# A change to a kernel

A Trainium2 kernel in raw Bass for eight cores. Each change is traced through the code before it is run; then its result is given, and at the end why.

## The inputs

From the reference program:

~~~python
kernel_name = 'mk_decoder_preln_d1_seqx_r4_9e0da5'
~~~

The reference program's inputs, by name, type and shape, before any split over the cores:

~~~text
x: float32 [32, 128, 256]
ctx_1024: float32 [32, 128, 256]
L0_attn_time_decay: float32 [256]
L0_attn_time_first: float32 [256]
L0_attn_time_mix_k: float32 [1, 1, 256]
L0_attn_time_mix_v: float32 [1, 1, 256]
L0_attn_time_mix_r: float32 [1, 1, 256]
L0_attn_W_key: float32 [256, 256]
L0_attn_W_value: float32 [256, 256]
L0_attn_W_receptance: float32 [256, 256]
L0_attn_W_output: float32 [256, 256]
L0_xattn_Wi: float32 [256, 256]
L0_xattn_bi: float32 [256]
L0_xattn_Wg: float32 [256, 256]
L0_xattn_bg: float32 [256]
L0_xattn_A: float32 [256, 256]
L0_xattn_Bm: float32 [256, 256]
L0_xattn_Wo: float32 [256, 256]
L0_xattn_bo: float32 [256]
L0_xattn_decay: float32 [1, 16, 1]
L0_ffn_w_gate: float32 [1024, 256]
L0_ffn_w_up: float32 [1024, 256]
L0_ffn_w_down: float32 [256, 1024]
~~~

## The kernel

This version passes the check below. Parts that the changes do not touch are left out, as marked.

~~~python
from collections import namedtuple
from contextlib import ExitStack
import concourse.bass as bass
from concourse import mybir
F32 = mybir.dt.float32
F16 = mybir.dt.float16
BF16 = mybir.dt.bfloat16
ALU = mybir.AluOpType
ACT = mybir.ActivationFunctionType
AX = mybir.AxisListType
CORES = 8
BATCH, T, D = 32, 128, 256
B = BATCH // CORES
INNER = 1024
P = 128
H = D // P
# ... lines 17 to 21 left out
LN_EPS = 1e-5
# ... lines 23 to 31 left out
TOKMAX = SMAX * B
Chunk = namedtuple("Chunk", "c p steps n first end seg set")
def make_chunks():
    out, t, seen = [], 0, {}
    for c, s in enumerate(STEPS):
        k = seen.get(s, 0)
        seen[s] = k + 1
        out.append(Chunk(c, c % 2, s, s * B, t, t + s, s + 1, (s, k % 2)))
        t += s
    return out
CHUNKS = make_chunks()
FIRST, SECOND, LAST = CHUNKS[0], CHUNKS[1], CHUNKS[-1]
SETS = sorted({s.set for s in CHUNKS})
# ... lines 45 to 58 left out
RING_STEPS = sorted([fill_step(j) for j in range(RING_READY, GROUPS)] + [keep_step(j) for j in range(GROUPS)]
                    + [s.end for s in CHUNKS[:-1]])
def ring_done(g):
    return 1 + RING_READY + sum(at <= g for at in RING_STEPS)
COLS = ["decay_rate", "first", "mix_k", "mix_v", "mix_r", "bi", "bg", "retain"]
def wait(eng, sem, value):
    if value > 0:
        eng.wait_ge(sem, value)
def run(step, start, pre, post, late, once, end):
    for piece, *part in start:
        piece(*part)
    for g in range(T):
        if step is not None:
            step(CHUNKS[[s.end > g for s in CHUNKS].index(True)], g)
# ... lines 73 to 75 left out
        for s in CHUNKS[:-1]:
            for at, piece, *part in (late if s.c == NCH - 2 else post):
                if s.end + at == g:
                    piece(s, *part)
        for s in CHUNKS[1:]:
# ... lines 81 to 83 left out
    for piece, *part in end:
# ... lines 85 to 93 left out
def decoder_layer(nc, x_d, ctx_d, cols_d, wk_d, wv_d, wr_d, wo_d, wi_d, wg_d, a_d, bm_d, wx_d,
                  bo_d, gate_d, up_d, down_d, out_d):
    with ExitStack() as ctx:
        def sb(name, shape, dt=F32):
            return ctx.enter_context(nc.sbuf_tensor(name, shape, dt))
        def sem(name):
            return ctx.enter_context(nc.semaphore(name))
        def sems(*names):
            return [sem(n) for n in names]
# ... lines 103 to 107 left out
        ps_a = bank("ps_a")
        ps_x = bank("ps_x")
        ps_f = bank("ps_f")
        ps_gu = pair(bank, "ps_gu")
        ps_ring = bank("ps_ring")
        cols = sb("cols", [P, len(COLS), H])
        wk, wv, wr, wo, wi, wg, wx = (sb(n, [P, H, D]) for n in ("wk", "wv", "wr", "wo", "wi", "wg", "wx"))
        w_now, w_before = ([sb(f"{n}{i}", [P, H, D]) for i in range(3)] for n in ("w_now", "w_before"))
        unmix = sb("unmix", [P, 3, H])
# ... lines 117 to 127 left out
        nhalf, eps = sb("nhalf", [P, 1]), sb("eps", [P, 1])
        magic, magic16, nmagic16 = (sb(n, [P, 1]) for n in ("magic", "magic16", "nmagic16"))
        wdec, nfirst, bgh = sb("wdec", [P, H]), sb("nfirst", [P, H]), sb("bgh", [P, H])
        def seg_tile(name, s):
            return sb(f"{name}_{s[0]}_{s[1]}", [P, H, B, s[0] + 1])
        def step_tile(name, s):
            return sb(f"{name}_{s[0]}_{s[1]}", [P, H, B, s[0]])
        dec_seg = {n: sb(f"dec_seg{n}", [P, H, B, n + 1]) for n in sorted(set(STEPS))}
        kseg, vseg, oseg, aseg, bseg, bvseg, pseg, qseg = (
            {s: seg_tile(n, s) for s in SETS}
            for n in ("kseg", "vseg", "oseg", "aseg", "bseg", "bvseg", "pseg", "qseg"))
        taur1 = step_tile("taur1", FIRST.set)
        dif = [{s: step_tile(f"dif{i}", s) for s in SETS} for i in range(3)]
        taur, ratio, fp, fq, den, rec, num, numg = (
            {s: step_tile(n, s) for s in SETS} for n in ("taur", "ratio", "fp", "fq", "den", "rec", "num", "numg"))
        cin = sb("cin", [P, H, B, T])
        ret_dec = {n: sb(f"ret_dec{n}", [P, H, B, n + 1]) for n in sorted(set(STEPS))}
        cseg, rseg = ({s: seg_tile(n, s) for s in SETS} for n in ("cseg", "rseg"))
        xin = sb("xin", [P, NCH, D])
        x2bo = sb("x2bo", [P, NCH, D])
        xn1, x2, xn2, x3, xc3, ot = (pair(sb, n, [P, D]) for n in ("xn1", "x2", "xn2", "x3", "xc3", "ot"))
# ... lines 149 to 154 stand in the diff
        xqm, xqT = pair(sb, "xqm", [P, D], F16), pair(sb, "xqT", [P, H, P], BF16)
        am3, amc, ramc, qs, sgh, hsc = (pair(sb, n, [P, 1]) for n in ("am3", "amc", "ramc", "qs", "sgh", "hsc"))
        th = pair(sb, "th", [P, UW])
        eg = pair(sb, "eg", [P, UW])
        idle = sb("idle", [P, 1])
        eg_last = sb("eg_last", [P, UNITS, UW])
        hid, hqm = sb("hid", [P, INNER]), sb("hqm", [P, INNER], F16)
        amh, amax, rmax, qh = (sb(n, [P, w]) for n, w in (("amh", UNITS), ("amax", 1), ("rmax", 1), ("qh", 1)))
# ... lines 163 to 165 left out
        ld_small, ld_ctx, ld_bo = sems("ld_small", "ld_ctx", "ld_bo")
        stored = [sem(f"stored{c}") for c in range(NCH)]
        ld_w = {n: sem(f"ld_{n}") for n in ("wk", "wv", "wr", "wo", "wi", "wg", "a", "bm", "wx")}
        ld_ffn = sems("ld_gate", "ld_up", "ld_down")
        zeroed, s_const, s_ident16, s_exp_w, s_cols, s_wdec, s_seg = sems(
            "zeroed", "s_const", "s_ident16", "s_exp_w", "s_cols", "s_wdec", "s_seg")
        s_warm, s_retdec = sem("s_warm"), sem("s_retdec")
        s_sgh, s_hsc, s_dq = sems("s_sgh", "s_hsc", "s_dq")
        s_ab, s_prep, s_ahi, s_alo = sems("s_ab", "s_prep", "s_ahi", "s_alo")
        s_wsum, s_wtot, s_wmean, s_wscale, s_wround, s_wclip, s_wq = sems(
            "s_wsum", "s_wtot", "s_wmean", "s_wscale", "s_wround", "s_wclip", "s_wq")
# ... lines 177 to 182 stand in the diff
        s_dif = sems("s_dif_decay", "s_dif_key", "s_dif_bonus")
        s_kvr = sems("s_k", "s_v", "s_r")
        s_o, s_exp, s_q, s_p, s_bv, carried_o = sems("s_o", "s_exp", "s_q", "s_p", "s_bv", "carried_o")
        carried_q, carried_p, carried_r = sems("carried_q", "carried_p", "carried_r")
        s_fq, s_den, s_rec, s_fp, s_num, s_numg, s_y = sems("s_fq", "s_den", "s_rec", "s_fp", "s_num", "s_numg", "s_y")
        pe_att, s_x2, s_x2bo, pe_xn2T = sems("pe_att", "s_x2", "s_x2bo", "pe_xn2T")
        s_csq, s_retr, s_ret, pe_inp, s_inp, pe_gate, s_tau, s_ginp = sems(
            "s_csq", "s_retr", "s_ret", "pe_inp", "s_inp", "pe_gate", "s_tau", "s_ginp")
        s_hi, s_lo, pe_rec, s_state = sems("s_hi", "s_lo", "pe_rec", "s_state")
        s_ring = sem("s_ring")
        s_taur1, s_silu = sems("s_taur1", "s_silu")
        pe_wx, s_x3, s_am3, s_amc, s_ramc, s_qs, s_xqm, pe_xqT, s_xqT = sems(
            "pe_wx", "s_x3", "s_am3", "s_amc", "s_ramc", "s_qs", "s_xqm", "pe_xqT", "s_xqT")
        pe_gu, s_th, s_eg, s_h, s_amh, s_amax, s_hmax, s_rmax, s_qh = sems(
            "pe_gu", "s_th", "s_eg", "s_h", "s_amh", "s_amax", "s_hmax", "s_rmax", "s_qh")
        pe_hqT, pe_dn, s_out = sems("pe_hqT", "pe_dn", "s_out")
# ... lines 199 to 201 left out
        def hb(t):
            return t.rearrange("p h b t -> p (h b) t")
        def flat(t):
            return t[:].rearrange("p h b t -> p (h b t)")
        def by_tb(t):
            return t.rearrange("p h b t -> p h t b")
        def tokens(t, s):
            return t[:, :, 0:s.n].rearrange("p h (t b) -> p h t b", b=B)
        def halves(ps, s):
            return ps[:, 0:H * s.n].rearrange("p (h n) -> p h n", h=H)
        def kvr_bank(s, i):
            return (ps_a, ps_f, ps_gu[0])[i] if s.c == 0 else ps_a
        def triples(first, n):
            a = first % RING * B * H * 3
            return ps_ring[:, a:a + n * B * H * 3].rearrange("p (b h i) -> p b h i", h=H, i=3)
        def spare_bank(g):
            return ps_rec[1 - CHUNKS[[s.end > g for s in CHUNKS].index(True)].p]
        def hidden_bank(s, u):
            return (*ps_gu, ps_a, ps_x)[u] if s is LAST else ps_gu[u % 2]
        def as_hbt(ps, s):
            return ps[:, 0:H * s.n].rearrange("p (h t b) -> p h b t", h=H, t=s.steps)
        def recs(chunks):
            return (len(REC_PARTS) - 1) * (chunks - 1) + 1 if chunks else 0
        def difference(eng, s, m):
            wait(eng, s_o, s.c + 1)
            before, now = hb(oseg[s.set][:, :, :, 0:s.steps]), hb(oseg[s.set][:, :, :, 1:s.seg])
            k = hb(kseg[s.set][:, :, :, 1:s.seg])
            a, b = ((before, now), (k, now), (before, k))[m]
            eng.tensor_tensor(hb(dif[m][s.set][:]), a, b, ALU.subtract).then_inc(s_dif[m], 1)
        def numerator(eng, s):
# ... lines 232 to 237 stand in the diff
            eng.tensor_tensor(tokens(yT[s.p], s), by_tb(numg[s.set][:]), by_tb(rec[s.set][:]),
                               ALU.mult).then_inc(s_y, 1)
        def normalise(eng, s, k, src, dst):
            n = s.n
            wait(eng, s_rs[k], s.c + 1)
            eng.tensor_scalar(dst, src, mv[k][s.p][0:n, 0:1], rs[k][s.p][0:n, 0:1], ALU.subtract, ALU.mult)\
                .then_inc(s_xn[k], 1)
        def norm1(eng, s):
            normalise(eng, s, 0, xin[0:s.n, s.c, :], xn1[s.p][0:s.n])
        def norm2(eng, s):
            normalise(eng, s, 1, x2[s.p][0:s.n], xn2[s.p][0:s.n])
        def gated_inp(eng, s):
            wait(eng, s_tau, s.c + 1)
            w = slice(0, s.n)
            eng.tensor_tensor(ginp[s.p][:, :, w], tau[s.p][:, :, w], inp[s.p][:, :, w], ALU.mult).then_inc(s_ginp, 1)
        def centre3(eng, s):
            wait(eng, s_mv[2], s.c + 1)
            eng.tensor_scalar(xc3[s.p][0:s.n], x3[s.p][0:s.n], mv[2][s.p][0:s.n, 0:1], None, ALU.subtract)\
                .then_inc(s_xn[2], 1)
        block = ctx.enter_context(nc.Block())
        @block.sync
        def _(sp):
            def load_x(s):
                sp.dma_start(xin[0:s.n, s.c, :], x_d[s.first * B:s.end * B]).then_inc(ld_x[s.c], 16)
            def weight(name, t, src):
# ... lines 263 to 272 stand in the diff
            weight("bm", ab, bm_d)
            sp.dma_start(bo[:], bo_d).then_inc(ld_bo, 16)
            weight("wi", wi, wi_d)
            weight("wg", wg, wg_d)
            for m, src in enumerate((gate_d, up_d, down_d)):
                sp.dma_start(w_in[:, m, :], src).then_inc(ld_ffn[m], 16)
            weight("wx", wx, wx_d)
            for s in CHUNKS[2:]:
                load_x(s)
            for s in CHUNKS:
                sp.wait_ge(s_out, s.c + 1)
                sp.dma_start(out_d[s.first * B:s.end * B], ot[s.p][0:s.n, :]).then_inc(stored[s.c], 16)
            for s in CHUNKS:
                sp.wait_ge(stored[s.c], 16)
        @block.gpsimd
        def _(pool):
            pool.memset(ident[:], 0.0).then_inc(zeroed, 1)
            pool.memset(nhalf[:], -0.5)
            pool.memset(eps[:], LN_EPS)
# ... lines 292 to 294 left out
            pool.memset(xnT[:, :, 0:B], 0.0)
            first = CHUNKS[0].set
            pool.memset(kseg[first][:, :, :, 0:1], NEG)
            pool.memset(bseg[first][:, :, :, 0:1], 0.0)
            pool.memset(bvseg[first][:, :, :, 0:1], 0.0)
# ... lines 300 to 304 left out
            pool.wait_ge(zeroed, 1)
            pool.affine_select(out=ident[:], in_=ident[:], compare_op=ALU.not_equal, fill=1.0, base=0,
                               pattern=[[-1, P]], channel_multiplier=1).then_inc(s_const, 1)
            pool.wait_ge(s_const, 1)
            pool.tensor_scalar(ident16[:], ident[:], 1.0, 0.0, ALU.mult, ALU.add).then_inc(s_ident16, 1)
            def on_pool(piece):
                return lambda s, *part: piece(pool, s, *part)
            def denominator(s):
# ... lines 313 to 323 stand in the diff
                    pool.wait_ge(s_wscale, 1)
                wait(pool, s_amc, s.c + 1)
                pool.tensor_scalar(sgh[p][0:n], amc[p][0:n], w_127[0:n, 0:1], 2.0 if s is LAST else 1.0, ALU.mult,
                                   ALU.mult).then_inc(s_sgh, 1)
                wait(pool, s_sgh, s.c + 1)
                pool.tensor_scalar(hsc[p][0:n], amc[p][0:n], w_127[0:n, 1:2],
                                   1.0 if s is LAST else sgh[p][0:n, 0:1], ALU.mult, ALU.mult).then_inc(s_hsc, 1)
            def down_scale(s):
# ... lines 332 to 336 left out
            def mix_weights_r(now):
                if now:
                    pool.wait_ge(ld_small, 16)
                    pool.wait_ge(ld_w["wr"], 16)
                else:
                    pool.wait_ge(s_unmix, 1)
                dst, done = (w_now[2], s_w_now[2]) if now else (w_before[2], s_w_before[2])
                for h in range(H):
                    share = cols[:, 4, h:h + 1] if now else unmix[:, 2, h:h + 1]
                    last = pool.tensor_scalar(dst[:, h], wr[:, h], share, 0.0, ALU.mult, ALU.add)
                last.then_inc(done, 1)
            def carry(s, t_from, t_to, ready, done):
                if s.c + 1 == NCH:
                    return
                wait(pool, ready, s.c + 1)
                pool.tensor_copy(hb(t_to[CHUNKS[s.c + 1].set][:, :, :, 0:1]),
                                 hb(t_from[s.set][:, :, :, s.steps:s.seg])).then_inc(done, 1)
# ... lines 354 to 361 stand in the diff
                pool.tensor_tensor(hb(numg[s.set][:]), hb(taur1[:]), hb(num[s.set][:]), ALU.mult).then_inc(s_numg, 1)
            def residual_bias(s):
                if s.c == 0:
                    pool.wait_ge(ld_bo, 16)
                wait(pool, s_x2, s.c + 1)
                pool.tensor_tensor(x2bo[0:s.n, s.c], x2[s.p][0:s.n], bo[0:s.n], ALU.add).then_inc(s_x2bo, 1)
            def ternary(m, j):
                pool.wait_ge(s_wclip, WPIECES * m + j + 1)
                w = slice(j * WP, (j + 1) * WP)
# ... lines 371 to 377 stand in the diff
            ], pre=[
                (-49, rstd, 0), (-30, on_pool(difference), 0), (-29, on_pool(difference), 1),
                (-28, on_pool(difference), 2), (-25, weigh), (-25, denominator), (-21, on_pool(numerator)),
                (-18, on_pool(quotient)), (-13, rstd, 1), (-5, carry, pseg, bvseg, s_p, carried_p), (-4, residual_bias),
                (-3, carry, qseg, bseg, s_q, carried_q), (-3, carry, oseg, kseg, s_o, carried_o),
                (-3, carry, rseg, cseg, s_retr, carried_r),
                (-3, on_pool(gated_inp)),
            ], post=[(5, on_pool(centre3)), (6, rstd, 2), (9, gate_scales), (32, down_scale)],
                late=[(5, on_pool(centre3)), (6, rstd, 2), (9, gate_scales), (26, down_scale)],
                once=[(4, residual_bias, FIRST)]
                + weight_pieces(ternary, TERNARY_AT),
# ... lines 389 to 394 stand in the diff
            def step(s, g):
                k = g - s.first
                wait(act, pe_rec, g + 1)
                if g == 0 or g in RING_STEPS:
                    act.wait_ge(s_ring, ring_done(g))
                if g == T - 1:
                    state = states[s.p][:, :, k * B:(k + 1) * B]
                else:
                    state = triples(g + 1, 1)[:, :, :, 2].rearrange("p b h -> p h b")
                act.activation(state, halves(ps_rec[s.p], s)[:, :, k * B:(k + 1) * B], ACT.Tanh,
                               scale=1.0 / PRE_SCALE).then_inc(s_state, 1)
            def mix_weights_now(i):
                act.wait_ge(ld_w[("wk", "wv")[i]], 16)
                for h in range(H):
                    last = act.activation(w_now[i][:, h], (wk, wv)[i][:, h], ACT.Copy, scale=cols[:, 2 + i, h:h + 1])
                last.then_inc(s_w_now[i], 1)
            def denominator(s):
                wait(act, s_fq, s.c + 1)
                act.activation(den[s.set][:], fq[s.set][:], ACT.Copy, scale=2.0, bias=2.0).then_inc(s_den, 1)
            def square_ctx(s):
                if s.c == 0:
                    act.wait_ge(ld_ctx, 16)
                act.activation(hb(cseg[s.set][:, :, :, 1:s.seg]), hb(cin[:, :, :, s.first:s.end]), ACT.Square)\
# ... lines 418 to 423 stand in the diff
                wait(act, pe_kvr[0], s.c + 1)
                act.activation(kseg[s.set][:, :, :, 1:s.seg], as_hbt(kvr_bank(s, 0), s), ACT.Copy).then_inc(s_kvr[0], 1)
            def evac_v(s):
                wait(act, pe_kvr[1], s.c + 1)
                act.activation(vseg[s.set][:, :, :, 1:s.seg], as_hbt(kvr_bank(s, 1), s), ACT.Copy).then_inc(s_kvr[1], 1)
            def evac_r(s):
                wait(act, pe_kvr[2], s.c + 1)
                act.activation(taur[s.set][:], as_hbt(kvr_bank(s, 2), s), ACT.Tanh, scale=0.5).then_inc(s_kvr[2], 1)
            def one_more(s):
                wait(act, s_kvr[2], s.c + 1)
                act.activation(taur1[:], taur[s.set][:], ACT.Copy, bias=1.0).then_inc(s_taur1, 1)
            def exp_decay(s):
# ... lines 436 to 438 left out
                for h in range(H):
                    last = act.activation(aseg[s.set][:, h, :, 1:s.seg], dif[0][s.set][:, h], ACT.Exp,
                                          bias=wdec[:, h:h + 1])
                last.then_inc(s_exp, 1)
            def exp_key(s):
                wait(act, s_dif[1], s.c + 1)
                act.activation(hb(bseg[s.set][:, :, :, 1:s.seg]), hb(dif[1][s.set][:]), ACT.Exp).then_inc(s_exp, 1)
            def exp_bonus(s):
                wait(act, s_dif[2], s.c + 1)
                for h in range(H):
                    last = act.activation(ratio[s.set][:, h], dif[2][s.set][:, h], ACT.Exp, bias=nfirst[:, h:h + 1])
                last.then_inc(s_exp, 1)
            def evac_inp(s):
                wait(act, pe_inp, s.c + 1)
                for h in range(H):
                    last = act.activation(inp[s.p][:, h, 0:s.n], halves(ps_x, s)[:, h], ACT.Identity,
                                          bias=cols[:, 5, h:h + 1])
                last.then_inc(s_inp, 1)
            def evac_gate(s):
                wait(act, pe_gate, s.c + 1)
                for h in range(H):
                    last = act.activation(tau[s.p][:, h, 0:s.n], halves(ps_x, s)[:, h], ACT.Tanh,
# ... lines 461 to 477 left out
            def evac_xq(s):
                wait(act, pe_xqT, s.c + 1)
                act.activation(xqT[s.p][:, :, 0:s.n], halves(ps_f, s), ACT.Identity, bias=nmagic16[:, 0:1])\
# ... lines 481 to 494 left out
            def take_silu_table():
                act.activation(idle[:], nhalf[:], ACT.Silu)
# ... lines 497 to 500 left out
                act.activation(hqm[0:s.n, w], hid[0:s.n, w], ACT.Identity, scale=qh[0:s.n, 0:1],
                               bias=magic16[0:s.n, 0:1]).then_inc(s_hq[q], 1)
            def evac_hq(s, q):
                k = NK // HALVES
                wait(act, pe_hqT, HALVES * s.c + q + 1)
                wait(act, pe_dn, s.c)
                act.activation(hqT[:, k * q:k * (q + 1), 0:s.n],
# ... lines 508 to 515 stand in the diff
            ], pre=[
                (-47, evac_norm), (-33, evac_k), (-20, square_ctx), (-29, exp_decay), (-28, exp_key), (-27, exp_bonus), (-26, evac_v),
                (-21, evac_r), (-7, evac_inp), (-4, evac_gate),
            ], post=[
                (9, quantise_x), (11, evac_xq), (14, silu_tanh, 0), (15, silu_tanh, 1), (19, silu_tanh, 2),
                (26, silu_tanh, 3),
                (32, quantise_h, 0), (33, quantise_h, 1), (34, evac_hq, 0), (39, evac_hq, 1),
            ], late=[
                (9, quantise_x), (11, evac_xq), (14, silu_tanh, 0), (15, silu_tanh, 1), (19, silu_tanh, 2),
                (20, silu_tanh, 3), (26, quantise_h, 0), (27, quantise_h, 1), (28, evac_hq, 0), (29, evac_hq, 1),
            ], once=weight_pieces(weight_sum, SUM_AT, SUM_SCALAR) + weight_pieces(round_weights, ROUND_AT), end=[
# ... lines 527 to 529 left out
        def _(dve):
# ... lines 531 to 540 left out
            def step(s, g):
# ... lines 542 to 545 left out
                dve.scalar_tensor_tensor(out=gs_hi[q][:, :, :, 2],
                                         in0=tau[s.p][:, :, k * B:(k + 1) * B].rearrange("p h b -> p b h"), scalar=1.0,
                                         in1=triples(g, 1)[:, :, :, 2], op0=ALU.add, op1=ALU.mult).then_inc(s_hi, 1)
# ... lines 549 to 553 left out
            def fill(j):
                g = GROUP * j
                s = CHUNKS[[s.end > g for s in CHUNKS].index(True)]
                k = (g - s.first) * B
# ... lines 558 to 560 left out
                dve.tensor_scalar(triples(g, GROUP)[:, :, :, 1].rearrange("p b h -> p h b"),
                                  tau[s.p][:, :, k:k + GROUP * B], 1.0, None, ALU.add).then_inc(s_ring, 1)
            def keep(first, last):
                s = CHUNKS[[s.end >= first for s in CHUNKS].index(True)]
                n = last - first + 1
                k = (first - 1 - s.first) * B
                dve.tensor_copy(states[s.p][:, :, k:k + n * B],
                                triples(first, n)[:, :, :, 2].rearrange("p b h -> p h b")).then_inc(s_ring, 1)
            def keep_group(j):
                g = GROUP * j
                keep(g + (g in [0] + [s.end for s in CHUNKS]), g + GROUP - 1)
            def constants():
# ... lines 573 to 575 left out
                dve.tensor_scalar(nfirst[:], cols[:, 1, :], -1.0, None, ALU.mult)
                dve.tensor_scalar(bgh[:], cols[:, 6, :], 0.5, None, ALU.mult)
                dve.tensor_scalar(wdec[:], wdec[:], -1.0, None, ALU.mult).then_inc(s_wdec, 1)
                dve.wait_ge(s_wdec, 1)
                for n in dec_seg:
                    for h in range(H):
                        dve.tensor_scalar(dec_seg[n][:, h, :, 1:], dec_seg[n][:, h, :, 1:], wdec[:, h:h + 1], None,
                                          ALU.add)
                    last = dve.memset(dec_seg[n][:, :, :, 0:1], NEG)
                last.then_inc(s_seg, 1)
            def retention_decay():
                dve.wait_ge(s_retdec, len(ret_dec))
                for n in ret_dec:
                    for h in range(H):
                        last = dve.tensor_scalar(ret_dec[n][:, h, :, 1:], ret_dec[n][:, h, :, 1:], cols[:, 7, h:h + 1],
                                                 None, ALU.add)
                last.then_inc(s_seg, 1)
            def retention(s):
# ... lines 594 to 597 left out
                dve.tensor_tensor_scan(flat(rseg[s.set]), flat(ret_dec[s.steps]), flat(cseg[s.set]), 0.0,
                                       ALU.mult, ALU.add).then_inc(s_retr, 1)
            def recurrence_weights(part):
                if part == 0:
                    dve.wait_ge(ld_w["a"], 16)
                    dve.wait_ge(ld_w["bm"], 16)
                    dve.scalar_tensor_tensor(out=ab[:], in0=a32[:], scalar=0.5, in1=ab[:], op0=ALU.mult, op1=ALU.add)\
# ... lines 605 to 616 left out
            def weight_sum(m, j):
                dve.wait_ge(ld_ffn[m], 16)
                dve.tensor_reduce(w_sum[:, m, j:j + 1], w_in[:, m, j * WP:(j + 1) * WP], AX.X, ALU.add,
                                  apply_absolute_value=True).then_inc(s_wsum_vector, 1)
            def weight_totals(m0, m1):
                dve.wait_ge(s_wsum, len([m for m, _ in SUM_START + SUM_SCALAR if m < m1]))
                dve.wait_ge(s_wsum_vector, len([m for m, _ in SUM_VECTOR if m < m1]))
                dve.tensor_reduce(w_tot[:, m0:m1], w_sum[:, m0:m1, :], AX.X, ALU.add).then_inc(s_wpart, 1)
            def weight_scales(m0, m1):
                k = 1 if m0 == 0 else 2
                dve.wait_ge(s_wtot, k)
                dve.tensor_scalar(w_mean[:, m0:m1], ps_gu[0][:, m0:m1], 1.0 / (INNER * D), Q_MIN, ALU.mult, ALU.max)\
# ... lines 629 to 638 left out
            def stats(s, k, src):
                n = s.n
                dve.bn_stats(st[k][s.p][0:n], src).then_inc(s_st[k], 1)
                wait(dve, s_st[k], s.c + 1)
                dve.bn_aggr(mv[k][s.p][0:n], st[k][s.p][0:n]).then_inc(s_mv[k], 1)
            def on_dve(piece):
                return lambda s: piece(dve, s)
            def stats1(s):
                wait(dve, ld_x[s.c], 16)
                stats(s, 0, xin[0:s.n, s.c, :])
# ... lines 649 to 654 stand in the diff
                for h in range(H):
                    last = dve.tensor_scalar(w_before[i][:, h], (wk, wv)[i][:, h], unmix[:, i, h:h + 1], None, ALU.mult)
                last.then_inc(s_w_before[i], 1)
            def scan_max(s):
                if s.c == 0:
                    dve.wait_ge(s_seg, 3)
                wait(dve, s_kvr[0], s.c + 1)
                wait(dve, carried_o, s.c)
                dve.tensor_tensor_scan(flat(oseg[s.set]), flat(dec_seg[s.steps]), flat(kseg[s.set]), 0.0,
                                       ALU.add, ALU.max).then_inc(s_o, 1)
            def scan_q(s):
                wait(dve, s_exp, 3 * s.c + 2)
                wait(dve, carried_q, s.c)
                dve.tensor_tensor_scan(flat(qseg[s.set]), flat(aseg[s.set]), flat(bseg[s.set]), 0.0,
                                       ALU.mult, ALU.add).then_inc(s_q, 1)
            def scan_p(s):
                wait(dve, s_bv, s.c + 1)
                wait(dve, carried_p, s.c)
                dve.tensor_tensor_scan(flat(pseg[s.set]), flat(aseg[s.set]), flat(bvseg[s.set]), 0.0,
                                       ALU.mult, ALU.add).then_inc(s_p, 1)
            def bonus_q(s):
                wait(dve, s_exp, 3 * s.c + 3)
                wait(dve, s_q, s.c + 1)
                dve.scalar_tensor_tensor(out=hb(fq[s.set][:]), in0=hb(ratio[s.set][:]), scalar=RATIO_MAX,
                                         in1=hb(qseg[s.set][:, :, :, 0:s.steps]), op0=ALU.min, op1=ALU.mult)\
                    .then_inc(s_fq, 1)
            def bonus_p(s):
                wait(dve, s_p, s.c + 1)
                dve.scalar_tensor_tensor(out=hb(fp[s.set][:]), in0=hb(ratio[s.set][:]), scalar=RATIO_MAX,
                                         in1=hb(pseg[s.set][:, :, :, 0:s.steps]), op0=ALU.min, op1=ALU.mult)\
                    .then_inc(s_fp, 1)
            def reciprocal(s, j):
                wait(dve, s_den, s.c + 1)
                a, b = REC_PARTS[j:j + 2] if s.c else (REC_PARTS[0], REC_PARTS[-1])
                w = slice(*(H * B * s.steps * i // REC_PARTS[-1] for i in (a, b)))
                dve.reciprocal(flat(rec[s.set])[:, w], flat(den[s.set])[:, w])\
                    .then_inc(s_rec, 1)
            def gate_y(s):
                wait(dve, s_kvr[2], s.c + 1)
                wait(dve, s_num, s.c + 1)
                dve.scalar_tensor_tensor(out=hb(numg[s.set][:]), in0=hb(taur[s.set][:]), scalar=1.0,
                                         in1=hb(num[s.set][:]), op0=ALU.add, op1=ALU.mult).then_inc(s_numg, 1)
            def residual1(s):
                wait(dve, pe_att, s.c + 1)
                wait(dve, s_x2bo, s.c - 1)
                dve.tensor_tensor(x2[s.p][0:s.n], xin[0:s.n, s.c, :], ps_x[0:s.n, 0:D], ALU.add).then_inc(s_x2, 1)
# ... lines 701 to 703 left out
            def retained(s):
                wait(dve, pe_xn2T, s.c + 1)
                wait(dve, s_retr, s.c + 1)
                dve.tensor_tensor(tokens(ret[s.p], s),
                                  ps_x[:, 0:H * s.n].rearrange("p (h t b) -> p h t b", h=H, b=B),
                                  by_tb(rseg[s.set][:, :, :, 1:s.seg]), ALU.mult).then_inc(s_ret, 1)
            def residual2(s):
                wait(dve, pe_wx, s.c + 1)
                wait(dve, s_x2bo, s.c + 1)
                dve.tensor_tensor(x3[s.p][0:s.n], ps_f[0:s.n, 0:D], x2bo[0:s.n, s.c], ALU.add).then_inc(s_x3, 1)
# ... lines 714 to 720 left out
            def scales3(s):
                n, p = s.n, s.p
                wait(dve, s_am3, s.c + 1)
                wait(dve, s_rs[2], s.c + 1)
                dve.tensor_scalar(amc[p][0:n], am3[p][0:n], rs[2][p][0:n, 0:1], Q_MIN, ALU.mult, ALU.max)\
# ... lines 726 to 729 left out
                dve.scalar_tensor_tensor(out=qs[p][0:n], in0=ramc[p][0:n], scalar=127.0, in1=rs[2][p][0:n],
                                         op0=ALU.mult, op1=ALU.mult).then_inc(s_qs, 1)
            def quantise_x(s):
                wait(dve, s_qs, s.c + 1)
                dve.tensor_scalar(xqm[s.p][0:s.n], xc3[s.p][0:s.n], qs[s.p][0:s.n, 0:1], MAGIC16, ALU.mult, ALU.add)\
                    .then_inc(s_xqm, 1)
            def gate_silu(s, u):
                wait(dve, s_th, UNITS * s.c + u + 1)
                wait(dve, s_h, UNITS * s.c + u - 1)
                dve.scalar_tensor_tensor(out=eg[u % 2][0:s.n], in0=th[u % 2][0:s.n], scalar=1.0,
                                         in1=hidden_bank(s, u)[0:s.n, 0:UW], op0=ALU.add, op1=ALU.mult)\
# ... lines 741 to 771 left out
            def residual3(s):
# ... lines 773 to 776 left out
                dve.scalar_tensor_tensor(out=ot[s.p][0:s.n], in0=ps_x[0:s.n, 0:D], scalar=dq[s.p][0:s.n, 0:1],
                                         in1=x3[s.p][0:s.n], op0=ALU.mult, op1=ALU.add).then_inc(s_out, 1)
            def quantise_h1(s):
# ... lines 780 to 782 left out
                w = slice(q * INNER // HALVES, (q + 1) * INNER // HALVES)
                dve.tensor_scalar(hqm[0:s.n, w], hid[0:s.n, w], qh[0:s.n, 0:1], MAGIC16, ALU.mult, ALU.add)\
                    .then_inc(s_hq[q], 1)
            def evac_hq1(s):
                q, k = HALVES - 1, NK // HALVES
                wait(dve, pe_hqT, HALVES * (s.c + 1))
                wait(dve, pe_dn, s.c)
                dve.tensor_scalar(hqT[:, k * q:k * (q + 1), 0:s.n],
# ... lines 791 to 800 stand in the diff
                (fill, 0),
            ], pre=[
                (-50, stats1), (-48, on_dve(norm1)), (-31, scan_max), (-26, scan_q), (-25, bonus_q), (-23, scan_p),
                (-23, reciprocal, 0), (-22, bonus_p), (-22, reciprocal, 1), (-21, reciprocal, 2),
                (-20, reciprocal, 3), (-19, gate_y), (-17, retention),
                (-15, residual1), (-14, stats2), (-12, on_dve(norm2)), (-10, retained),
            ], post=[
                (2, residual2), (3, stats3), (7, absmax3), (8, scales3),
# ... lines 809 to 816 left out
            ], once=[
# ... lines 818 to 821 left out
                + [(s.end, keep, s.end, s.end) for s in CHUNKS[:-1]]
                + weight_pieces(weight_sum, SUM_AT_VECTOR, SUM_VECTOR) + weight_pieces(clip_weights, CLIP_AT), end=[
# ... lines 824 to 829 left out
        def _(pe):
            pe.wait_ge(s_warm, 1)
            def keep_warm(n, spare=ps_rec[1], add=False):
                for a in range(0, n, WARM_N):
                    w = min(WARM_N, n - a)
                    pe.matmul(spare[:, 0:w], warm[:, 0:P], warm[:, 0:w], start=not add, stop=True,
                              skip_group_check=add)
            pe.wait_ge(s_ident16, 1)
            def step(s, g):
# ... lines 839 to 841 left out
                def out(m):
                    return ps_rec[s.p][:, m * s.n + k * B:m * s.n + (k + 1) * B]
# ... lines 844 to 846 left out
                for m in range(H):
                    for k2 in range(H):
                        for w in (a_hi, a_lo):
                            pe.matmul(out(m), w[:, k2, m * P:(m + 1) * P], gs_hi[q][:, :, k2, 2], start=False,
                                      stop=False, skip_group_check=True)
                wait(pe, s_lo, g)
                for m in range(H):
                    for k2 in range(H):
                        last = pe.matmul(out(m), a_hi[:, k2, m * P:(m + 1) * P], gs_lo[q][:, :, k2, 2], start=False,
                                         stop=(k2 == H - 1), skip_group_check=True)
# ... lines 857 to 860 left out
                                        ident[0:s.n, 0:s.n])
                return last
            def project(dst, w, src, s, m):
                for k in range(H):
                    last = pe.matmul(halves(dst, s)[:, m], w[:, k, m * P:(m + 1) * P], src[:, k, 0:s.n],
                                     start=(k == 0), stop=(k == H - 1))
                return last
            def project_tokens(dst, w, src, s, k):
                return pe.matmul(dst[0:s.n, 0:D], src[:, k, 0:s.n], w[:, k, :], start=(k == 0), stop=(k == H - 1))
            def norm1_T(s):
# ... lines 871 to 879 stand in the diff
                w = (w_before if before else w_now)[i]
                a = s.first * B + (0 if before else B)
                for k in range(H):
                    last = pe.matmul(kvr_bank(s, i)[:, m * s.n:(m + 1) * s.n], w[:, k, m * P:(m + 1) * P],
                                     xnT[:, k, a:a + s.n], start=(not before and k == 0), stop=(before and k == H - 1))
                if m == H - 1 and before:
                    last.then_inc(pe_kvr[i], 1)
            def att_out(s, k):
                if k == 0:
                    if s.c == 0:
                        pe.wait_ge(ld_w["wo"], 16)
# ... lines 891 to 894 left out
                last = project_tokens(ps_x, wo, yT[s.p], s, k)
                if k == H - 1:
                    last.then_inc(pe_att, 1)
            def norm2_T(s):
                wait(pe, s_xn[1], s.c + 1)
                transposes(ps_x, xn2[s.p], s).then_inc(pe_xn2T, 1)
            def inp_mm(s, m):
                if m == 0:
                    if s.c == 0:
                        pe.wait_ge(ld_w["wi"], 16)
                    wait(pe, s_ret, s.c + 1)
                last = project(ps_x, wi, ret[s.p], s, m)
                if m == H - 1:
                    last.then_inc(pe_inp, 1)
            def gate_mm(s, m):
                if m == 0:
                    if s.c == 0:
                        pe.wait_ge(ld_w["wg"], 16)
                    wait(pe, s_inp, s.c + 1)
                last = project(ps_x, wg, inp[s.p], s, m)
                if m == H - 1:
                    last.then_inc(pe_gate, 1)
            def preactivation(s, gated, m):
                if m == 0:
# ... lines 919 to 922 left out
                    else:
                        wait(pe, s_state, CHUNKS[s.c - 1].first)
                w, src = ((ab, inp), (an, ginp))[gated]
                for k in range(H):
                    last = pe.matmul(halves(ps_rec[s.p], s)[:, m], w[:, k, m * P:(m + 1) * P], src[s.p][:, k, 0:s.n],
                                     start=(not gated and m == 0 and k == 0), stop=False, skip_group_check=True)
                if s is FIRST and gated and m == H - 1:
                    last.then_inc(pe_rec, 1)
            def state_out(s, k):
                if k == 0:
                    if s.c == 0:
                        pe.wait_ge(ld_w["wx"], 16)
                    if s is LAST:
                        pe.wait_ge(s_state, T)
                    pe.wait_ge(s_ring, ring_done(s.end))
                    wait(pe, s_xqT, s.c)
                last = project_tokens(ps_f, wx, states[s.p], s, k)
                if k == H - 1:
                    last.then_inc(pe_wx, 1)
            def weight_total(m0, m1):
                pe.wait_ge(s_wpart, 1 if m0 == 0 else 2)
                pe.matmul(ps_gu[0][:, m0:m1], ones[:], w_tot[:, m0:m1], start=True, stop=True).then_inc(s_wtot, 1)
            def xq_T(s):
                wait(pe, s_xqm, s.c + 1)
                for h in range(H):
                    last = pe.matmul(ps_f[:, h * s.n:(h + 1) * s.n], xqm[s.p][0:s.n, h * P:(h + 1) * P],
                                     ident16[0:s.n, 0:s.n], start=True, stop=True)
                last.then_inc(pe_xqT, 1)
            def gate_up(s, u):
# ... lines 952 to 958 left out
                elif s is not LAST:
# ... lines 960 to 966 left out
            def hidden_T(s, q):
                wait(pe, s_hq[q], s.c + 1)
                for k in range(NK // HALVES):
                    c = q * NK // HALVES + k
                    last = pe.matmul(ps_gu[q][:, k * s.n:(k + 1) * s.n], hqm[0:s.n, c * P:(c + 1) * P],
                                     ident16[0:s.n, 0:s.n], start=True, stop=True)
                last.then_inc(pe_hqT, 1)
            def down(s, q):
                if q == 0:
# ... lines 976 to 978 left out
                    if s is LAST:
                        wait(pe, s_h, UNITS * NCH)
                wait(pe, s_hqT[q], s.c + 1)
                for k in range(q * NK // HALVES, (q + 1) * NK // HALVES):
                    last = pe.matmul(ps_x[0:s.n, 0:D], hqT[:, k, 0:s.n], w_q[:, 2, k * D:(k + 1) * D],
# ... lines 984 to 1005 left out
            def all_kvr(s, i):
                return [(kvr, s, i, m, before) for m in range(H) for before in (False, True)]
# ... lines 1008 to 1011 left out
            placed = [(s.first + at, columns[piece]) for s in CHUNKS[1:] for at, piece, *_ in pre]
            placed += [(s.end + at, columns[piece]) for s in CHUNKS[:-1]
                       for at, piece, *_ in (late if s.c == NCH - 2 else post)]
            weight_sums = [(14, weight_total, 0, 2), (17, weight_total, 2, 3)]
            placed += [(at, columns[piece]) for at, piece, *_ in weight_sums]
            once = list(weight_sums)
            for g in range(T):
                missing = BUSY - sum(n for at, n in placed if at == g)
                if missing > 0:
# ... lines 1021 to 1027 stand in the diff
                (inp_mm, FIRST, 1), (keep_warm, WARM_N), (gate_mm, FIRST, 0), (gate_mm, FIRST, 1),
                (preactivation, FIRST, 0, 0), (preactivation, FIRST, 0, 1),
                (preactivation, FIRST, 1, 0), (preactivation, FIRST, 1, 1),
            ], pre=pre, post=post, late=late, once=once, end=[
                (state_out, LAST, 0), (state_out, LAST, 1), (keep_warm, 12 * WARM_N, ps_rec[0]), (xq_T, LAST),
                (keep_warm, 2 * WARM_N, ps_rec[0]), (gate_up, LAST, 0), (gate_up, LAST, 1), (gate_up, LAST, 2), (gate_up, LAST, 3),
                (keep_warm, 19 * WARM_N, ps_rec[0]), (hidden_T, LAST, 0), (hidden_T, LAST, 1), (keep_warm, 2 * WARM_N, ps_rec[0]),
                (down, LAST, 0), (down, LAST, 1)])
def kernel(**inputs):
# ... lines 1037 to 1045 left out
    cols = [get[a_ + "time_decay"], get[a_ + "time_first"], get[a_ + "time_mix_k"], get[a_ + "time_mix_v"],
            get[a_ + "time_mix_r"], get[x_ + "bi"], get[x_ + "bg"],
            np.repeat(get[x_ + "decay"].reshape(-1), D // get[x_ + "decay"].size)]
    shared = {
        "cols": np.stack([half_cols(c.reshape(-1)) for c in cols], axis=1),
        "wk": by_rows(get[a_ + "W_key"]), "wv": by_rows(get[a_ + "W_value"]),
# ... lines 1052 to 1060 left out
    for core in range(CORES):
        mine = slice(core * B, (core + 1) * B)
        feeds.append({
            "in_x": np.ascontiguousarray(get["x"][mine].transpose(1, 0, 2).reshape(T * B, D)),
            "in_ctx": np.ascontiguousarray(get["ctx_1024"][mine].reshape(B, T, H, P).transpose(3, 2, 0, 1)),
            **shared})
    nc = bacc.Bacc("TRN2", target_bir_lowering=False, num_devices=CORES)
    names = ["x", "ctx", "cols", "wk", "wv", "wr", "wo", "wi", "wg", "a", "bm", "wx", "bo", "gate", "up", "down"]
    args = [nc.dram_tensor(f"in_{n}", feeds[0][f"in_{n}"].shape, F32, kind="ExternalInput").ap() for n in names]
    out = nc.dram_tensor("out", (T * B, D), F32, kind="ExternalOutput").ap()
    decoder_layer(nc, *args, out)
    r = run_bass_kernel_spmd(nc, feeds, core_ids=list(range(CORES)))
    y = [r.results[c]["out"].reshape(T, B, D).transpose(1, 0, 2) for c in range(CORES)]
    return np.concatenate(y, axis=0)
~~~

## The check

Each version is built for the chip and then run in the instruction-level simulator with its race detector on. The run must end, and the outputs must be finite and agree with the reference within bounds. A version can fail by a data race, a semaphore race, a deadlock, NaN or inf, wrong values, a read of memory that it has not written, or a refusal by the build. The simulator fills memory that was never written with NaN and refuses most reads of bytes that still belong to an earlier tile.

## Change 1, to the kernel above

~~~diff
--- before.py
+++ after.py
@@ -149,6 +149,7 @@
         st, mv, ve, rs = ([pair(sb, f"{n}{k}", [P, w]) for k in range(3)]
                           for n, w in (("st", 6), ("mv", 2), ("ve", 1), ("rs", 1)))
         xnT = sb("xnT", [P, H, B + T * B])
+        xk_now, xkT = (sb(n, [P, H, FIRST.n]) for n in ("xk_now", "xkT"))
         yT, ret, inp, tau, ginp = (pair(sb, n, [P, H, TOKMAX]) for n in ("yT", "ret", "inp", "tau", "ginp"))
         states = pair(sb, "states", [P, H, TOKMAX])
         gs_hi, gs_lo = pair(sb, "gs_hi", [P, B, H, 3], F16), pair(sb, "gs_lo", [P, B, H, 3], F16)
@@ -177,6 +178,7 @@
         s_wpart, s_wsum_vector = sems("s_wpart", "s_wsum_vector")
         s_st, s_mv, s_ve, s_rs, s_xn = ([sem(f"{n}{k}") for k in range(3)]
                                         for n in ("s_st", "s_mv", "s_ve", "s_rs", "s_xn"))
+        s_xk_now, s_xkT, s_xnT_half = sems("s_xk_now", "s_xkT", "s_xnT_half")
         pe_xnT, s_xnT, s_unmix = sems("pe_xnT", "s_xnT", "s_unmix")
         s_w_now, s_w_before = ([sem(f"{n}_{i}") for i in "kvr"] for n in ("s_w_now", "s_w_before"))
         pe_kvr = sems("pe_k", "pe_v", "pe_r")
@@ -232,6 +234,9 @@
             wait(eng, s_fp, s.c + 1)
             eng.tensor_tensor(hb(num[s.set][:]), hb(fp[s.set][:]), hb(vseg[s.set][:, :, :, 1:s.seg]),
                                ALU.add).then_inc(s_num, 1)
+        def weighted(eng, s):
+            eng.tensor_tensor(hb(bvseg[s.set][:, :, :, 1:s.seg]), hb(bseg[s.set][:, :, :, 1:s.seg]),
+                              hb(vseg[s.set][:, :, :, 1:s.seg]), ALU.mult).then_inc(s_bv, 1)
         def quotient(eng, s):
             wait(eng, s_numg, s.c + 1)
             wait(eng, s_rec, recs(s.c + 1))
@@ -263,10 +268,9 @@
                 sp.dma_start(t[:], src).then_inc(ld_w[name], 16)
             load_x(CHUNKS[0])
             sp.dma_start(cols[:], cols_d).then_inc(ld_small, 16)
-            weight("wk", wk, wk_d)
             weight("wv", wv, wv_d)
+            load_x(CHUNKS[1])
             weight("wr", wr, wr_d)
-            load_x(CHUNKS[1])
             sp.dma_start(cin[:], ctx_d).then_inc(ld_ctx, 16)
             weight("wo", wo, wo_d)
             weight("a", a32, a_d)
@@ -313,11 +317,9 @@
                 wait(pool, s_fq, s.c + 1)
                 pool.tensor_scalar(hb(den[s.set][:]), hb(fq[s.set][:]), 2.0, 2.0, ALU.mult, ALU.add).then_inc(s_den, 1)
             def rstd(s, k):
-                n = s.n
                 wait(pool, s_mv[k], s.c + 1)
-                pool.tensor_tensor(ve[k][s.p][0:n], mv[k][s.p][0:n, 1:2], eps[0:n], ALU.add).then_inc(s_ve[k], 1)
-                wait(pool, s_ve[k], s.c + 1)
-                pool.tensor_tensor(rs[k][s.p][0:n], ve[k][s.p][0:n], nhalf[0:n], ALU.pow).then_inc(s_rs[k], 1)
+                pool.tensor_scalar(rs[k][s.p][0:s.n], mv[k][s.p][0:s.n, 1:2], LN_EPS, -0.5, ALU.add, ALU.pow)\
+                    .then_inc(s_rs[k], 1)
             def gate_scales(s):
                 n, p = s.n, s.p
                 if s.c == 0:
@@ -354,8 +356,7 @@
             def weigh(s):
                 wait(pool, s_exp, 3 * s.c + 2)
                 wait(pool, s_kvr[1], s.c + 1)
-                pool.tensor_tensor(hb(bvseg[s.set][:, :, :, 1:s.seg]), hb(bseg[s.set][:, :, :, 1:s.seg]),
-                                   hb(vseg[s.set][:, :, :, 1:s.seg]), ALU.mult).then_inc(s_bv, 1)
+                weighted(pool, s)
             def gate_y(s):
                 wait(pool, s_taur1, s.c + 1)
                 wait(pool, s_num, s.c + 1)
@@ -371,7 +372,7 @@
                 pool.tensor_scalar(w_q[:, m, w], w_in[:, m, w], -MAGIC, 1.0, ALU.add, ALU.mult).then_inc(s_wq, 1)
             run(None, start=[
                 (rstd, FIRST, 0), (mix_weights_r, True), (mix_weights_r, False), (rstd, SECOND, 0),
-                (weigh, FIRST), (numerator, pool, FIRST), (gate_y, FIRST),
+                (numerator, pool, FIRST), (gate_y, FIRST),
                 (carry, FIRST, oseg, kseg, s_o, carried_o), (carry, FIRST, qseg, bseg, s_q, carried_q),
                 (carry, FIRST, pseg, bvseg, s_p, carried_p), (rstd, FIRST, 1),
                 (carry, FIRST, rseg, cseg, s_retr, carried_r),
@@ -389,6 +390,7 @@
                 end=[(rstd, LAST, 2), (gate_scales, LAST), (down_scale, LAST)])
         @block.scalar
         def _(act):
+            act.dma_start(wk[:], wk_d).then_inc(ld_w["wk"], 16)
             act.wait_ge(ld_small, 16)
             act.activation(wdec[:], cols[:, 0, :], ACT.Exp).then_inc(s_exp_w, 1)
             act.wait_ge(s_ident16, 1)
@@ -418,6 +420,10 @@
                     .then_inc(s_csq, 1)
             def evac_norm(s):
                 wait(act, pe_xnT, s.c + 1)
+                if s is FIRST:
+                    act.activation(xnT[:, 0, B:B + s.end * B], halves(ps_a, s)[:, 0], ACT.Copy).then_inc(s_xnT_half, 1)
+                    act.activation(xnT[:, 1, B:B + s.end * B], halves(ps_a, s)[:, 1], ACT.Copy).then_inc(s_xnT, 1)
+                    return
                 act.activation(xnT[:, :, B + s.first * B:B + s.end * B], halves(ps_a, s), ACT.Copy)\
                     .then_inc(s_xnT, 1)
             def evac_k(s):
@@ -508,8 +514,8 @@
                                ps_gu[q][:, 0:k * s.n].rearrange("p (k n) -> p k n", k=k),
                                ACT.Identity, bias=nmagic16[:, 0:1]).then_inc(s_hqT[q], 1)
             run(step, start=[
-                (mix_weights_now, 0), (evac_norm, FIRST), (mix_weights_now, 1), (evac_k, FIRST),
-                (exp_decay, FIRST), (evac_v, FIRST), (exp_key, FIRST), (exp_bonus, FIRST), (denominator, FIRST),
+                (evac_norm, FIRST), (mix_weights_now, 1), (mix_weights_now, 0), (evac_k, FIRST),
+                (exp_decay, FIRST), (exp_key, FIRST), (exp_bonus, FIRST), (evac_v, FIRST), (denominator, FIRST),
                 (evac_norm, SECOND), (evac_r, FIRST), (one_more, FIRST), (square_ctx, FIRST),
             ] + [(weight_sum, *mj) for mj in SUM_START] + [
                 (evac_k, SECOND), (evac_inp, FIRST), (evac_gate, FIRST),
@@ -649,6 +655,22 @@
             def unmixed():
                 dve.wait_ge(ld_small, 16)
                 dve.tensor_scalar(unmix[:], cols[:, 2:5, :], -1.0, 1.0, ALU.mult, ALU.add).then_inc(s_unmix, 1)
+            def keys_now(s):
+                wait(dve, pe_xnT, s.c + 1)
+                for h in range(H):
+                    last = dve.tensor_scalar(xk_now[:, h], halves(ps_a, s)[:, h], cols[:, 2, h:h + 1], None, ALU.mult)
+                last.then_inc(s_xk_now, 1)
+            def mix_keys(s):
+                dve.wait_ge(s_unmix, 1)
+                dve.wait_ge(s_xk_now, 1)
+                for h in range(H):
+                    dve.wait_ge((s_xnT_half, s_xnT)[h], 1)
+                    dve.scalar_tensor_tensor(out=xkT[:, h], in0=xnT[:, h, 0:s.n], scalar=unmix[:, 0, h:h + 1],
+                                             in1=xk_now[:, h], op0=ALU.mult, op1=ALU.add).then_inc(s_xkT, 1)
+            def weigh(s):
+                wait(dve, s_exp, 3 * s.c + 2)
+                wait(dve, s_kvr[1], s.c + 1)
+                weighted(dve, s)
             def mix_weights_before(i):
                 dve.wait_ge(s_unmix, 1)
                 dve.wait_ge(ld_w[("wk", "wv")[i]], 16)
@@ -791,10 +813,12 @@
                                   ps_gu[q][:, 0:k * s.n].rearrange("p (k n) -> p k n", k=k), -MAGIC16, None, ALU.add)\
                     .then_inc(s_hqT[q], 1)
             run(step, start=[
-                (stats1, FIRST), (unmixed,), (norm1, dve, FIRST), (mix_weights_before, 0), (constants,),
-                (mix_weights_before, 1), (retention_decay,), (stats1, SECOND), (scan_max, FIRST),
+                (stats1, FIRST), (unmixed,), (norm1, dve, FIRST), (constants,),
+                (keys_now, FIRST), (mix_keys, FIRST), (mix_weights_before, 1), (mix_weights_before, 0),
+                (retention_decay,), (stats1, SECOND), (scan_max, FIRST),
                 (difference, dve, FIRST, 0), (difference, dve, FIRST, 1), (difference, dve, FIRST, 2),
-                (norm1, dve, SECOND), (scan_q, FIRST), (bonus_q, FIRST), (scan_p, FIRST), (bonus_p, FIRST),
+                (norm1, dve, SECOND), (scan_q, FIRST), (bonus_q, FIRST), (weigh, FIRST), (scan_p, FIRST),
+                (bonus_p, FIRST),
                 (reciprocal, FIRST, 0), (quotient, dve, FIRST), (retention, FIRST), (residual1, FIRST),
                 (stats2, FIRST), (norm2, dve, FIRST), (retained, FIRST), (recurrence_weights, 0),
                 (recurrence_weights, 1), (recurrence_weights, 2), (recurrence_weights, 3), (gated_inp, dve, FIRST),
@@ -871,9 +895,18 @@
                 wait(pe, s_xn[0], s.c + 1)
                 wait(pe, *((s_kvr[0], 1) if s is SECOND else (s_kvr[2], s.c)))
                 transposes(ps_a, xn1[s.p], s).then_inc(pe_xnT, 1)
+            def mixed_keys(s, k):
+                if k == 0:
+                    pe.wait_ge(ld_w["wk"], 16)
+                wait(pe, s_xkT, k + 1)
+                for m in range(H):
+                    last = pe.matmul(halves(kvr_bank(s, 0), s)[:, m], wk[:, k, m * P:(m + 1) * P], xkT[:, k],
+                                     start=(k == 0 and m == 0), stop=(k == H - 1), skip_group_check=True)
+                if k == H - 1:
+                    last.then_inc(pe_kvr[0], 1)
             def kvr(s, i, m, before):
                 if m == 0 and not before:
-                    if s.c == 0:
+                    if s.c == (i == 0):
                         pe.wait_ge(s_w_now[i], 1)
                         pe.wait_ge(s_w_before[i], 1)
                     wait(pe, *((s_xnT, s.c + 1), (s_kvr[0], s.c + 1), (s_kvr[1], s.c + 1))[i if s.c else 0])
@@ -1021,7 +1054,7 @@
                     once.append((g, keep_warm, missing, spare_bank(g),
                                  any(s.first - 5 <= g < s.first for s in CHUNKS[1:])))
             run(step, start=[(norm1_T, FIRST)]
-                + all_kvr(FIRST, 0) + all_kvr(FIRST, 1) + all_kvr(FIRST, 2)
+                + [(mixed_keys, FIRST, 0), (mixed_keys, FIRST, 1)] + all_kvr(FIRST, 1) + all_kvr(FIRST, 2)
                 + [(norm1_T, SECOND), (keep_warm, 2 * WARM_N)] + all_kvr(SECOND, 0)
                 + [(keep_warm, 4 * WARM_N), (att_out, FIRST, 0), (att_out, FIRST, 1),
                 (keep_warm, 6 * WARM_N), (norm2_T, FIRST), (keep_warm, 2 * WARM_N), (inp_mm, FIRST, 0),
~~~

### Trace

1. The hunks, in order.
 - SBUF tiles `xk_now` and `xkT` are added, each `[P, H, FIRST.n]`.
 - Semaphores `s_xk_now, s_xkT, s_xnT_half` are added.
 - Helper `weighted` holds the old `bvseg` product.
 - Sync queue: `wk` leaves it and `load_x(CHUNKS[1])` moves ahead of `wr`.
 - Pool `rstd` becomes one `tensor_scalar` (add, pow), without `ve`.
 - Pool `weigh` calls `weighted`, and its FIRST call leaves the pool start list.
 - ACT issues the `wk` DMA.
 - ACT `evac_norm` for FIRST splits into two activations on `ps_a`, signalling `s_xnT_half` and `s_xnT`.
 - ACT start list: `evac_norm` now leads, `mix_weights_now` 1 precedes 0, and `evac_v` follows the exps.
 - DVE gains `keys_now` (reads `ps_a`), `mix_keys` and its own `weigh`; its start list is reordered.
 - PE gains `mixed_keys` (writes `ps_a`), and the first-use guard in `kvr` changes. `all_kvr(FIRST, 0)` is replaced.

2. Growth is two tiles of H * FIRST.n fp32 per partition. TOKMAX tiles of the same shape exist many times over. The growth is small and the total cannot be formed, since other tiles are left out.

3. `wk` load: `act.dma_start(wk[:], wk_d).then_inc(ld_w["wk"], 16)`. It is the only increment of that semaphore now, as the sync line is removed. Readers: ACT `mix_weights_now(0)` waits 16, DVE `mix_weights_before(0)` waits 16, PE `mixed_keys` waits 16 at k=0. All three wait for the full count. ACT is a legal issuer of a plain DMA. Closed.

4. `rstd`: operands are `mv` in SBUF and two immediates, with output `rs` in SBUF. Pool touches no PSUM. It waits for `s_mv[k]` and increments `s_rs[k]` once per chunk as before. `s_ve` is no longer incremented, and its only printed waits were in the removed lines. The arithmetic (var+eps)^-0.5 is unchanged. Closed.

5. `kvr` guard: `if s.c == (i == 0)`. For FIRST, i=0 is no longer called. For FIRST i=1 and i=2, 0 == False holds, so the weight waits run. For SECOND i=0, 1 == True holds, so `s_w_now[0]` and `s_w_before[0]` are awaited. Later chunks follow on the same PE queue. Closed.

6. Is there a cycle in the start lists? PE `norm1_T(FIRST)` gives `pe_xnT`=1. ACT `evac_norm` and DVE `keys_now` both need only that. DVE `mix_keys` then needs `s_unmix`, `s_xk_now`, `s_xnT_half` and `s_xnT`, all produced by then without PE. PE `mixed_keys` gets `s_xkT` 1 and 2, giving `pe_kvr[0]`=1. ACT passes `mix_weights_now` and `evac_k`; DVE passes `mix_weights_before` and `scan_max`. `exp_decay`, `exp_key` and `exp_bonus` need the three differences, which DVE issues before `scan_q`. `evac_v` comes after `exp_bonus` and needs `pe_kvr[1]`, which PE delivers independently. DVE `weigh(FIRST)` waits `s_exp` 2 and `s_kvr[1]` 1, both reachable. `scan_p` follows on `s_bv`. No cycle on printed lines.

7. `mix_keys` reads: `xk_now` is guarded by `dve.wait_ge(s_xk_now, 1)`, and only the last of the two writes increments; both are on DVE's in-order queue. `xnT[:, h, 0:s.n]` covers columns 0..n-1: the first B are the pool memset, the rest come from `evac_norm`. The memset stands earlier on the pool queue than `rstd(FIRST)`, whose `s_rs[0]` DVE awaited in `norm1`. Half h=0 waits `s_xnT_half`, half h=1 waits `s_xnT`. `cols` is covered by `ld_small` in `unmixed`. Closed.

8. Arithmetic of `mixed_keys`. It contracts `wk[:, k]` with now*mix + before*(1-mix), which equals the old two-weight sum. Group flags: `start=(k == 0 and m == 0)` clears the bits across the bank. m=1, k=0 then overwrites and k=1 accumulates. By the Trainium skill's PSUM page this is the sound idiom for two column-disjoint groups in a bank. Values are right if the bank is free when PE starts.

9. Is `ps_a` free at that point? `kvr_bank(s, 0)` for FIRST is `ps_a`, the bank that holds the transposed norm. Its readers are ACT `halves(ps_a, s)[:, 0]`, then ACT `halves(ps_a, s)[:, 1]`, and DVE `keys_now` on both halves. PE at k=0 runs `wait(pe, s_xkT, 1)`, then writes m=0 and m=1, thus columns 0..2n-1.
 What does `s_xkT`=1 imply? It is raised by the h=0 pass of `mix_keys`, which waited `s_unmix`, `s_xk_now` (both DVE reads finished) and `s_xnT_half` (ACT's first read finished). It did not wait `s_xnT`; that wait belongs to h=1 and precedes only `s_xkT`=2.
 So ACT's second activation, reading columns n..2n-1, may still be running when PE issues m=1, k=0 into those columns. Does another PE wait order it? `ld_w["wk"]` concerns a DMA. Earlier `norm1_T` waits precede the data. The wait for `s_xnT` in `kvr` comes after `mixed_keys`. Nothing orders the read before the write.

10. The old path had this edge: `kvr(FIRST, 0, ...)` waited `(s_xnT, 1)` after the whole single evacuation before writing `ps_a`. The split moved it to k=1. The overlap concerns the same bytes, and also the bank: even m=0 writes the bank ACT is reading, which the skill's PSUM page calls a collision. If PE wins, the second half of `xnT` is corrupted.

11. A second place: `keys_now` on DVE and `evac_norm` on ACT both start on `pe_xnT`=1 and read `ps_a` with no order between them. The PSUM page counts reads against reads from two engines in one bank × quadrant as a collision too. This adds to the same class of fault.

12. Remaining places. `norm1_T(SECOND)` waits `s_kvr[0]` 1 before reusing `ps_a`, so `evac_k` has read it. `weighted` on DVE reads `bseg` and `vseg` after the `s_exp` and `s_kvr[1]` waits. Its `bvseg` tile is fed to `scan_p` through `s_bv` on the same count (one per chunk, FIRST from DVE, later from pool). The later pool `weigh(SECOND)` depends on `s_exp` 5, which comes after ACT's FIRST work and SECOND's differences; the FIRST product is ordered by `scan_p` waiting `s_bv` 1 on DVE before the scans of SECOND. Closed.

13. Weighing: no build refusal, cycle or wrong count appears. The unordered pair is PE's m=1, k=0 write to `ps_a` against ACT's second-half read, missing an edge on every schedule. The forecast is a data race on `ps_a`, with the two unordered reads of step 11 behind it.

Verdict before the run: it fails with a data race (chance of passing: 6 in 100).

### Result

The version was refused by the build.

~~~text
AssertionError: tensor_scalar on nc.gpsimd: op0=add and op1=pow must each be one of bypass, add, subtract, mult, max, min, is_equal, is_gt, is_ge, is_le, is_lt, the Pool engine's TENSOR_SCALAR op set (neuron-cc: NCC_IXCG966 "Instruction engine check failed (Pool)"; a bit-vector op pair is a Vector-engine-only form there, NCC_IBIR766). not_equal and the bit-vector ops run on nc.vector.tensor_scalar; divide, pow, mod and abs_max on neither engine's tensor_scalar
  line 291, in decoder_layer: @block.gpsimd
  line 373, in _: run(None, start=[
  line 69, in run: piece(*part)
  line 321, in rstd: pool.tensor_scalar(rs[k][s.p][0:s.n], mv[k][s.p][0:s.n, 1:2], LN_EPS, -0.5, ALU.add, ALU.pow)\
~~~

## Trying a fix

No step found the refusal: step 4 closed `rstd` by checking its operands, not its op pair. The message says that `tensor_scalar` on `nc.gpsimd` takes no `pow`, with `op0=add` and `op1=pow`. The trace ends in the new `rstd` line, reached by the Pool start list. The change had merged an add and a `tensor_tensor` with `ALU.pow`, a form the passing kernel built. The repair can restore those two instructions and the wait on `s_ve[k]` between them; moving the power to Vector would not help, since the message bars `pow` there too. No other printed `tensor_scalar` uses it. Behind the refusal stands the fault of step 9: `s_xkT` at 1 does not cover ACT's second read of `ps_a`. Only `s_xnT` at 1 does, so `mixed_keys` has to wait for it before its first write, where the bank is reused.

~~~diff
--- before.py
+++ after.py
@@ -319,6 +319,8 @@
             def rstd(s, k):
                 wait(pool, s_mv[k], s.c + 1)
-                pool.tensor_scalar(rs[k][s.p][0:s.n], mv[k][s.p][0:s.n, 1:2], LN_EPS, -0.5, ALU.add, ALU.pow)\
-                    .then_inc(s_rs[k], 1)
+                n = s.n
+                pool.tensor_tensor(ve[k][s.p][0:n], mv[k][s.p][0:n, 1:2], eps[0:n], ALU.add).then_inc(s_ve[k], 1)
+                wait(pool, s_ve[k], s.c + 1)
+                pool.tensor_tensor(rs[k][s.p][0:n], ve[k][s.p][0:n], nhalf[0:n], ALU.pow).then_inc(s_rs[k], 1)
             def gate_scales(s):
                 n, p = s.n, s.p
@@ -899,4 +901,5 @@
                 if k == 0:
                     pe.wait_ge(ld_w["wk"], 16)
+                    pe.wait_ge(s_xnT, 1)
                 wait(pe, s_xkT, k + 1)
                 for m in range(H):
~~~

The power returns to the form that built before; `ve`, `eps`, `nhalf` and `s_ve` are still declared, and `s_ve[k]` again gains one per chunk. The new wait orders both ACT reads before PE writes `ps_a`, while `s_xkT` orders the DVE reads. ACT needs only `pe_xnT` to raise `s_xnT`, so no cycle arises. The remaining risk is the pair of unordered reads of step 11, or a left-out line; a pass is likelier than not. Chance of passing: 77 in 100.

The patched version failed with a data race.

~~~text
PsumBankConflict: PSUM bank conflict (core 0): Activation READ(ps_a) and the earlier DVE READ(ps_a) both use PSUM bank 2, partitions 0-31, and nothing orders them: the earlier instruction is DVE instruction #19 and engine Activation is only synchronized with DVE instructions through #11. Two engines may not access one 2048-byte PSUM bank within the same 32-partition quadrant at the same time, reads included and whether or not their bytes overlap (here partitions 0-127 on DVE and 0-127 on Activation): the bank is one single-ported RAM per partition and the hardware does not arbitrate. On trn2 the NEFF runs to completion and NRT reports TRAINIUM_NC_ERROR_TYPE_PSUM_COLLISION (NRT_EXEC_COMPLETED_WITH_ERR, code 1004), a colliding read can return corrupted data and a colliding Activation or DVE write is mostly dropped; measured for every pairing of a PE write, an Activation read or write and a DVE read or write in one block, clean across quadrants and across banks. Order the two with a semaphore wait, or put them on different banks. (neuron-cc's scheduler fences such pairs, in a pass conco
~~~

### A second try, on top of the first

The run shows that the build refusal is gone and that another fault, which it hid, now shows: the pair of unordered reads of step 11. The message names Activation's read of `ps_a` and the earlier DVE read, instruction #19, in bank 2, with Activation synchronized with DVE only through #11. In the code, `keys_now` and the FIRST branch of `evac_norm` both start on `pe_xnT` at 1, and neither waits for the other. The change set this off by giving `ps_a` a second reader. A repair can order the two engines. `s_xk_now` rises on the last of the two DVE reads, so one wait for it in the FIRST branch puts both ACT reads behind both DVE reads. The opposite order, with `keys_now` behind `s_xnT`, would leave `s_xnT_half` without use. Later chunks have only the ACT read.

~~~diff
--- before.py
+++ after.py
@@ -424,4 +424,5 @@
                 wait(act, pe_xnT, s.c + 1)
                 if s is FIRST:
+                    act.wait_ge(s_xk_now, 1)
                     act.activation(xnT[:, 0, B:B + s.end * B], halves(ps_a, s)[:, 0], ACT.Copy).then_inc(s_xnT_half, 1)
                     act.activation(xnT[:, 1, B:B + s.end * B], halves(ps_a, s)[:, 1], ACT.Copy).then_inc(s_xnT, 1)
~~~

ACT now reads `ps_a` only after both DVE reads have completed, and PE still waits for `s_xnT` before writing. The new risk is a cycle: `keys_now` stands behind `norm1` and `constants` on DVE. Those likely need only loads, the memsets, `s_rs[0]` from Pool's `rstd` and `s_exp_w`, which ACT raises before its start list, so none is expected. `s_xk_now` gains exactly one. A further fault hidden by this one remains possible but has no printed sign. Chance of passing: 84 in 100.

The patched version passed the check.

The run confirms that the three edits together pass the check; the patched version was not run on a chip. The Pool edit removes the refused instruction, and ACT's wait for `s_xk_now` orders the reads in the reported conflict. PE's wait for `s_xnT` was not tested alone. The first try's "Only `s_xnT` at 1 does" is too narrow: `s_xkT` at 2 also covers ACT's second read, since the h=1 pass of `mix_keys` waits for `s_xnT` before it raises the count. The patch cures these faults. It gives up the fused `rstd`, the overlap of `keys_now` with the evacuation, and PE's start after the first half. Making `keys_now` wait for `s_xnT` would also order the reads. The second forecast guessed at left-out lines of `constants`.

## Why change 1 failed

The rule that decides the build comes from its message: both ops of a Pool `tensor_scalar` must be in that instruction's own op set, and `pow` is not. The removed lines were protected by the kind of instruction: they raised to the power in a `tensor_tensor`, with the exponent in the tile `nhalf`.

The run after the refusal was mended showed a second fault. By the Trainium skill's PSUM page, two engines may not access one bank in the same quadrant at the same time, reads included. Before the change ACT alone read the transposed norm of FIRST from `ps_a`, so no second reader had to be ordered. The wait for `s_xnT` in `kvr(FIRST, 0, ...)` also held PE's next write behind that read. Step 9's missing edge follows from the code, but no run reported it, since the first try already supplied the wait.

On a chip. The build refuses this version, so no program exists and nothing reaches a chip.

The trace in hindsight. Step 4 went wrong. It checked the operands, the count of `s_rs[k]` and the value, and wrote "Closed" without asking which ops the new instruction takes. The removed lines showed `pow` only in a `tensor_tensor`, with constants from the tiles `eps` and `nhalf`, on an engine where `tensor_scalar` with immediates was already used for `den`. That detour was the sign to question the new form. Step 13's "no build refusal" rests on this.

Step 11 holds: once the build went through, the run reported its two reads of `ps_a`. Steps 9 and 10 hold by the code, since `s_xkT` at 1 does not imply `s_xnT`, but that race was never run without the added wait. The forecast put it first, while the build stopped before any race could be found.

To carry over. When two instructions are fused into one of another kind, check each ALU op against the set that this engine accepts for the new instruction; here `pow` was accepted in a Pool `tensor_tensor` and refused in `tensor_scalar`. When a PSUM bank gains a reader on a second engine in the same quadrant, order the two readers as well.
